# A change to a kernel

A Trainium2 kernel in raw Bass. Each change is traced through the code before it is run; then its result is given, and at the end why.

## The inputs

The reference program's inputs, by name, type and shape:

~~~text
x: float32 [4, 1024, 256]
ctx_1024: float32 [4, 77, 256]
mask_BxS2_ik1: int32 [4, 77]
g_xattn: float32 [2]
g_ffn: float32 [2]
L0_ffn_gate_w: float32 [8, 256]
L0_ffn_gate_b: float32 [8]
L0_ffn_w1: float32 [8, 256, 256]
L0_ffn_b1: float32 [8, 256]
L0_ffn_w3: float32 [8, 256, 256]
L0_ffn_b3: float32 [8, 256]
L0_ffn_w2: float32 [8, 256, 256]
L0_ffn_b2: float32 [8, 256]
L0_ffn_ws1: float32 [512, 256]
L0_ffn_bs1: float32 [512]
L0_ffn_ws3: float32 [512, 256]
L0_ffn_bs3: float32 [512]
L0_ffn_ws2: float32 [256, 512]
L0_ffn_bs2: float32 [256]
L1_xattn_Wq: float32 [256, 16]
L1_xattn_bq: float32 [16]
L1_xattn_Wk: float32 [256, 16]
L1_xattn_bk: float32 [16]
L1_xattn_Wv: float32 [256, 16]
L1_xattn_bv: float32 [16]
L1_xattn_Wo: float32 [256, 256]
L1_xattn_bo: float32 [256]
L1_ffn_w_gate: int32 [768, 256]
L1_ffn_w_up: int32 [768, 256]
L1_ffn_w_down: int32 [256, 768]
~~~

## The kernel

This version passes the check below. Parts that the changes do not touch are left out, as marked.

~~~python
from contextlib import ExitStack
import concourse.bass as bass
from concourse import mybir
B, S, D, KV = 4, 1024, 256, 77
NE, F = 8, 256
SF, LF = 512, 768
DH, NH = 16, 16
P = 128
KD = D // P
T = B * S
GT = 4
NG = T // (P * GT)
# ... lines 13 to 20 left out
P2 = 2 * P
# ... lines 22 to 26 left out
NL = HALVED // GB
EPS = 1e-5
NEG = -1e30
# ... lines 30 to 35 stand in the diff
F32 = mybir.dt.float32
F32R = mybir.dt.float32r
BF16 = mybir.dt.bfloat16
F16 = mybir.dt.float16
I32 = mybir.dt.int32
U32 = mybir.dt.uint32
def flamingo_kernel(nc, i, out):
    ctx = ExitStack()
    with ctx:
        sems = {}
        def sem(name):
            if name not in sems:
                sems[name] = ctx.enter_context(nc.semaphore(name))
            return sems[name]
        start = (nc.sbuf_base + 31) // 32 * 32
        class Area:
            def __init__(self, at, end):
                self.at, self.end = at, end
            def put(self, name, shape, dt):
                n = 1
                for s in shape[1:]:
                    n *= s
                size = (n * (2 if dt in (BF16, F16) else 4) + 31) // 32 * 32
                t = nc.alloc_sbuf_tensor_at(name, shape, dt, offset=self.at).ap()
                self.at += size
                assert self.at <= self.end, (name, self.at, self.end)
                return t
            def put_turned(self, name, shape):
                at = self.at
                plain = self.put(name, shape, F32)
                return plain, Area(at, self.at).put(f"{name}r", shape, F32R)
        top = nc.sbuf_usable_end // 32 * 32
        keep = Area(start, top)
# ... lines 69 to 84 left out
        halfpow = keep.put("halfpow", [P, 8], F32)
        row_of = keep.put("row_of", [3, 3], F32)
        expert_no = keep.put("expert_no", [P, NE], F32)
        expert_row = keep.put("expert_row", [P, NE], F32)
        tile_no = keep.put("tile_no", [NE, NP], F32)
# ... lines 90 to 96 stand in the diff
        cnt_i = keep.put("cnt_i", [NE, 3], I32)
        cnt_f = keep.put("cnt_f", [NE, 2], F32)
        pairs_to = keep.put("pairs_to", [NE, 2], F32)
# ... lines 100 to 108 left out
        padpos = keep.put("padpos", [1, NE], I32)
        rank_base = keep.put("rank_base", [P, NE], BF16)
        pos_all = keep.put("pos_all", [P, NG, 2, GT], F32)
        expert_all = keep.put("expert_all", [P, NG, 2, GT], F32)
        out_row = keep.put("out_row", [P, NG, 2, GT], U32)
        row_shift = keep.put("row_shift", [P, NE], F32)
# ... lines 115 to 125 stand in the diff
        area_s = wa.at
        wsh = wa.put("wsh", [P, 6, 512], F32R)
        wsl = wa.put("wsl", [P, 6, 512], F32R)
        area_b = wa.at
        w1 = Area(area_b, top)
        xin, xinr = zip(*(w1.put_turned(f"xin{p}", [P, GT, D]) for p in range(2)))
        ctxC = w1.put("ctxC", [P, KD, B, KV], F32)
        mean_of = w1.put("mean_of", [P, P], F32)
# ... lines 134 to 170 left out
        w0 = Area(area_b2, top)
# ... lines 172 to 176 left out
        maski = w0.put("maski", [1, B * KV], I32)
        ints = w0.put("ints", [P, P], I32)
        gains_raw = w0.put("gains_raw", [P, 4], F32)
        assert w0.at <= w1.at
        cb = Area(area_b, area_b2)
        b13 = cb.put("b13", [P, NE, 2 * F], F32)
        b2 = cb.put("b2", [P, NE, D], F32)
        c2 = Area(area_b2, top)
        wint = c2.put("wint", [P, 9, 512], F16)
        m4Th = [c2.put(f"m4Th{c}", [P, KD, GT * P], F16) for c in range(GB)]
        m4Tl = [c2.put(f"m4Tl{c}", [P, KD, GT * P], F16) for c in range(GB)]
        cx = Area(area_x, area_y)
        yg = [cx.put(f"yg{p}", [P, 2, D], F32) for p in range(3)]
# ... lines 190 to 197 stand in the diff
        area_c = c2.at
        c2.at = area_c + 8192
        area_e = c2.at
        lnT = [[c2.put(f"lnT0{q}", [P, KD, GT * P], F32R) for q in "hl"]]
        c1 = Area(area_c, area_e)
# ... lines 203 to 205 left out
        w13_size, w2_size = KD * 2 * F * 4, KD * D * 4
        ck = Area(area_a + 6 * w13_size, area_a + NE * w13_size)
# ... lines 208 to 216 left out
        ck2 = Area(area_a + 2 * NE * w13_size + 6 * w2_size, area_a + 2 * NE * w13_size + NE * w2_size)
        wo = ck2.put("wo", [P, KD, D], F32)
        b13r = ck2.put("b13r", [NE, 2 * F], F32)
# ... lines 220 to 254 left out
        bank = ctx.enter_context(nc.psum_tensor("bank", [P, 8, 512], F32))
        xs = nc.dram_tensor("rows_by_expert", [ROWS, D], F32, kind="Internal").ap()
        ys = nc.dram_tensor("expert_out", [NT * P, D], F32, kind="Internal").ap()
        xmid = nc.dram_tensor("x_shared", [T, D], F32, kind="Internal").ap()
# ... lines 259 to 263 left out
        late_rows = nc.dram_tensor("late_rows", [NL, 2, P, KD * GT * P], F32, kind="Internal").ap()
# ... lines 265 to 283 left out
            b = 6 if f == NG else full_pair(f, 2)
            return bank[:, b + h, :].rearrange("p (j d) -> p j d", j=2)
        def last_pair(n, m):
# ... lines 287 to 292 stand in the diff
            return KINDS[u] == "P"
        def tile_slot(u):
            n = KINDS[:u].count(KINDS[u])
            return n if pair(u) else NP + n
# ... lines 297 to 311 left out
        def _(sp):
            def small(dst, src, name="small_in"):
                sp.dma_start(dst, src).then_inc(sem(name), 16)
# ... lines 315 to 318 left out
            def load_expert(e):
                c = e % 3
                sp.wait_ge(sem(f"low_done{c}"), e // 3 + 2)
                src = i["wexp"][bass.ds(e * (3 * P) + 2 * P, P), :]
                sp.dma_start(stage[c], src).then_inc(sem(f"stage_in{c}"), 16)
# ... lines 324 to 327 left out
            def store_late(f):
# ... lines 329 to 331 left out
                for q, part in enumerate((n2Th, n2Tl)):
                    dst = late_rows[f // GB, q].rearrange("p (k n) -> p k n", k=KD)[:, :, here]
                    sp.dma_start(dst, part[:, :, half].bitcast(F32)).then_inc(sem("n2T_out"), 16)
# ... lines 335 to 348 left out
            small(maski, i["mask"].rearrange("b s -> (b s)").unsqueeze(0), "mask_in")
# ... lines 350 to 357 left out
            for dst, src in ((wk.rearrange("p k j -> p (k j)"), "wk"), (wv.rearrange("p k j -> p (k j)"), "wv"),
                             (wqT, "wqT"), (wo.rearrange("p k j -> p (k j)"), "wo"), (bqk, "bqk"), (bvr, "bv")):
                small(dst, i[src], "l1_in")
            small(b13r, i["b13"], "l1_in")
# ... lines 362 to 364 left out
            def step(g, p, load=True):
                if g - 1 < HALVED:
                    store_late(g - 1)
                if g + 1 < NG:
# ... lines 369 to 374 stand in the diff
            load_expert(1)
            step(1, 1)
            sp.wait_ge(sem("filled"), 3)
            small(vo0[96:97, :, :], i["bo"].unsqueeze(1).broadcast_to([1, B, D]), "bo_in")
            for g in range(2, NG):
                step(g, g % 2, load=(g + 2 < NG))
                if g < 6:
                    spare = xs[SPARE + (g - 2) * 2 * P:SPARE + (g - 1) * 2 * P, :].rearrange("(a p) d -> p a d", p=P)
                    small(spare, zeros.unsqueeze(1).broadcast_to([P, 2, D]), "spare_out")
                if g == 5:
                    sp.wait_ge(sem("setup_copied"), 7)
# ... lines 386 to 391 left out
            for e in range(NE):
                row = sp.value_load(padpos[0:1, e:e + 1], min_val=0, max_val=SPARE - P)
                sp.dma_start(xs[bass.ds(row, P), :], zeros).then_inc(sem("pad_out"), 16)
            def rows_of_unit(t, u, which):
                n, at = P2 if pair(u) else P, tile_slot(u)
# ... lines 397 to 402 left out
            def load_tile(u):
                src = rows_of_unit(xs, u, 0)
                if u >= 4:
                    sp.wait_ge(sem("tx_done"), u - 3)
                sp.dma_start(tile_of(xg[u % 4], u), src).then_inc(sem(f"tile_in{u % 4}"), 16)
            def load_weights(u):
                at, c = tile_slot(u), u % 3
                e = sp.value_load(tile_expert[0:1, at:at + 1], min_val=0, max_val=NE - 1)
                src = i["wexp"][bass.ds(e * (3 * P), 2 * P), :].rearrange("(k p) n -> p k n", k=KD)
                if u >= 3:
                    sp.wait_ge(sem("low_done0"), EARLY[0] + u - 2)
                sp.dma_start(wraw[c], src).then_inc(sem(f"stage_in{c}"), 16)
            def store_tile(u):
                dst = rows_of_unit(ys, u, 1)
                sp.wait_ge(sem("y_sum_done"), u + 1)
                sp.dma_start(dst, tile_of(yg[u % 3], u)).then_inc(sem(f"tile_out{u % 3}"), 16)
            sp.wait_ge(sem("l1_out"), 64)
            sp.wait_ge(sem("table_done"), 1)
            load_weights(0)
            sp.wait_ge(sem("table_done"), 3)
# ... lines 423 to 465 left out
            def load_a(b):
                if b >= 3:
                    sp.wait_ge(sem("out_done"), 4 * (b - 2))
                src = xmid[b * S:(b + 1) * S, :].rearrange("(c p j) d -> p c j d", c=GB, p=P)
                sp.dma_start(xa[b % 3], src).then_inc(sem(f"xa_in{b % 2}"), 16)
# ... lines 471 to 494 left out
        def _(pool):
            def chained(ins):
                pool_count[0] += 1
                ins.then_inc(sem("pool_const"), 1)
                pool.wait_ge(sem("pool_const"), pool_count[0])
# ... lines 500 to 519 left out
            def rstd_first(g):
# ... lines 521 to 523 left out
                pool.tensor_scalar(ve[0], mv[0][:, :, 1], EPS, None, ALU.add).then_inc(sem("var0"), 1)
# ... lines 525 to 528 left out
                pool.tensor_tensor(rstd1[g % 2], ve[0], halfpow[:, 0:GT], ALU.pow).then_inc(sem("rstd0"), 1)
            def rstd_second(g):
# ... lines 531 to 533 left out
                pool.tensor_tensor(rstd2, ve[1], halfpow[:, 0:GT], ALU.pow).then_inc(sem("rstd1"), 1)
# ... lines 535 to 537 left out
            def rstd_half(h):
                n = slice(2 * h, 2 * h + 2)
                pool.wait_ge(sem("var1"), 2 * h + 1)
                pool.tensor_tensor(rstd2[:, n], ve[1][:, n], halfpow[:, n], ALU.pow).then_inc(sem("rstd1"), 1)
# ... lines 542 to 544 left out
            def shared_low(c, n):
                pool.wait_ge(sem(f"high_done{c % 3}"), n)
                pool.tensor_tensor(wsl[:, c, :], stage[c % 3], wsh[:, c, :], ALU.subtract).then_inc(sem(f"low_done{c % 3}"), 1)
            def scatter(f, p, ks=(0, 1), tiles=range(GT)):
                pool.wait_ge(sem("pos_done"), f + 1)
                for k in ks:
                    for j in tiles:
                        pool.indirect_dma_start(
                            out=xs, out_offset=bass.IndirectOffsetOnAxis(ap=pos[p][:, k, j:j + 1], axis=0),
                            in_=n2[p][:, j, :], in_offset=None).then_inc(sem(f"scattered{p}"), 16)
            def step(g, p, more=True):
# ... lines 556 to 558 left out
                scatter(f, 1 - p, (0,), first)
                scatter(f, 1 - p, (0,), second)
                if more:
# ... lines 562 to 567 stand in the diff
            rstd_half(0)
            rstd_first(1)
            shared_low(4, 2)
# ... lines 571 to 637 left out
            def rstd3(which, u, used):
# ... lines 639 to 641 left out
                pool.tensor_scalar(ve3[which][:, r_], mv3[which][:, r_, 1], EPS, scaled, ALU.add, ALU.mult).then_inc(sem(f"var{which}"), 1)
# ... lines 643 to 710 left out
            rstd3(0, 6, "n3_done")
            rstd3(0, 7, "n3_done")
            rstd3(1, 6, "n4_done")
# ... lines 714 to 721 stand in the diff
            def expert_high(g):
                if g >= 6:
                    act.wait_ge(sem("setup_copied"), 8)
                    act.wait_ge(sem("l1_out"), 64)
                stage_high(g % 3, w2h[:, g, :], g // 3 + 3)
            def ln2_apply(g, p, tiles=range(GT)):
# ... lines 728 to 730 left out
                for j in tiles:
                    act.activation(n2[p][:, j, :], x1[p][:, j, :], ACT.Identity, bias=nb2[:, j:j + 1],
                                   scale=rstd2[:, j:j + 1]).then_inc(sem("n2_done"), 1)
            def t1_copy(g, banks=(4, 5), ks=range(KD)):
                act.wait_ge(sem("s_done"), halves(g - 1))
                for k in ks:
                    act.wait_ge(sem("t1_done"), KD * g + k + 1)
                    copy(n1T[:, k, :], bank[:, banks[k], :]).then_inc(sem("n1T_done"), 1)
            def t1_copy_half(h):
                act.wait_ge(sem("t1_done"), h + 1)
                copy(n1T[:, :, 2 * h * P:(2 * h + 2) * P], bank[:, 4 + h, :].rearrange("p (k n) -> p k n", k=KD))\
                    .then_inc(sem("n1T_done"), 1)
            def softmax(g, tiles=range(GT)):
# ... lines 744 to 746 left out
                for j in tiles:
                    act.activation(probs[:, j, :], bank[:, 6, j * P:j * P + KV], ACT.Exp, bias=negmax[:, j:j + 1],
                                   scale=rstd1[g % 2][:, j:j + 1], accum_out=psums[:, j:j + 1]).then_inc(sem("probs_done"), 1)
            def softmax_half(h):
                act.wait_ge(sem("negmax_done"), 2 * h + 2)
                for j in range(2 * h, 2 * h + 2):
                    act.activation(probs[:, j, :], bank[:, 6 - 4 * h, (j % 2) * P:(j % 2) * P + KV], ACT.Exp,
                                   bias=negmax[:, j:j + 1], scale=rstd1[0][:, j:j + 1],
                                   accum_out=psums[:, j:j + 1]).then_inc(sem("probs_done"), 1)
            def pt_copy(g):
                act.wait_ge(sem("pv_done"), GT * g)
                act.wait_ge(sem("pt_done"), halves(g))
                copy(probsT, bank[0:KV, 7, :]).then_inc(sem("probsT_done"), 1)
            def pt_copy_half(h):
                act.wait_ge(sem("pt_done"), h + 1)
                copy(probsT[:, 2 * h * P:(2 * h + 2) * P], bank[0:KV, 2 if h else 7, 0:2 * P]).then_inc(sem("probsT_done"), 1)
# ... lines 763 to 769 left out
            def hidden_high(f, m):
# ... lines 771 to 774 left out
                copy(hh[:, m, n], sil[m % 2][:, n]).then_inc(sem("hh_done"), 1)
            def t2_copy(g, ks=range(KD)):
                act.wait_ge(sem("t2_done"), halves(g))
                act.wait_ge(sem("n2T_out"), 32 * min(g, HALVED))
                for k in ks:
                    copy(n2Th[:, k, :], bank[:, 4 + k, :]).then_inc(sem("n2Th_done"), 1)
# ... lines 781 to 784 left out
            def logit_copy(f):
# ... lines 786 to 788 left out
                copy(logitT, bank[0:2 * NE, 7, :]).then_inc(sem("logitT_done"), 1)
# ... lines 790 to 792 left out
            def keys_copy():
                act.wait_ge(sem("setup_mm"), 1)
                act.activation(kT.rearrange("j b s -> j (b s)"), bank[0:DH, 2, 0:B * KV], ACT.Identity, bias=bqk[:, 1:2])\
                    .then_inc(sem("setup_copied"), 1)
                act.activation(vT.rearrange("j b s -> j (b s)"), bank[:, 7, 0:B * KV], ACT.Identity, bias=bvr)\
                    .then_inc(sem("setup_copied"), 1)
            def queries_copy():
                act.wait_ge(sem("setup_mm"), 2)
                for m in range(KD):
                    copy(kq0[:, m, :, :].rearrange("p b s -> p (b s)"), bank[:, piece_bank(2, m), 0:B * KV])\
                        .then_inc(sem("setup_copied"), 1)
                copy(kb0, bank[0:KV, piece_bank(2, 1), 400:400 + B]).then_inc(sem("setup_copied"), 1)
            def outs_copy(h):
                act.wait_ge(sem("setup_mm"), 3 + h)
                act.wait_ge(sem("filled"), 3)
                copy(vo0[0:KV, 2 * h:2 * h + 2, :].rearrange("p b d -> p (b d)"), bank[0:KV, piece_bank(3 + h, 0), :])\
# ... lines 809 to 815 stand in the diff
                silu(f, 0)
                if g > 1:
                    pt_copy(g)
# ... lines 819 to 842 left out
                t2_copy(g, (1,))
                if nxt:
                    softmax(g + 1, first)
# ... lines 846 to 851 stand in the diff
                             (bs13.rearrange("p a m -> p (a m)"), i["bs13"]), (bs2f, i["bs2"].partition_broadcast(3))):
                act.dma_start(dst, src).then_inc(sem("small_in"), 16)
            t1_copy_half(0)
# ... lines 855 to 871 left out
            ln2_apply(0, 0, range(2, GT))
            pt_copy(1)
            t2_copy_half(1)
# ... lines 875 to 885 stand in the diff
            silu(f, 1)
            hidden_high(f, 1)
            silu(f, 2)
            hidden_high(f, 2)
# ... lines 890 to 910 stand in the diff
                    act.wait_ge(sem("hb_done"), tile_slot(u) - NP + 1)
                    act.activation(hb[u % 2][:, 0:F], hb[u % 2][:, 0:F], ACT.Silu).then_inc(sem("silu2_done"), 1)
            def high_of(u):
                if u >= 2:
# ... lines 915 to 921 stand in the diff
            def out_copy(u):
                n = D * (2 if pair(u) else 1)
# ... lines 924 to 926 left out
                copy(yg[u % 3].rearrange("p j d -> p (j d)")[:, 0:n], bank[:, 6 + u % 2, 0:n]).then_inc(sem("y_done"), 1)
            act.wait_ge(sem("table_done"), 3)
# ... lines 929 to 944 left out
            def norm(which, u, src, dst, done, tiles):
                act.wait_ge(sem(f"shift{which}"), which * (NG + 1) + u + 1)
                for j in tiles:
                    m = u % GB * GT + j
                    act.activation(dst[:, j, :], src[:, j, :], ACT.Identity, bias=nb3[which][:, m:m + 1],
                                   scale=rs3[which][:, m:m + 1]).then_inc(sem(done), 1)
# ... lines 951 to 958 left out
            def copy_n3(u, ks=range(KD)):
                if u >= GB:
                    act.wait_ge(sem("s3_done"), u - 1)
                for k in ks:
                    act.wait_ge(sem("t3_done"), KD * u + k + 1)
                    copy(n3T[:, k, u % GB, :], bank[:, 4 + 2 * (u % GB) + k, :]).then_inc(sem("n3T_done"), 1)
            def softmax3(b):
# ... lines 966 to 970 left out
                for c in range(GB):
                    act.activation(attnT[0:KV, c, :], bank[0:KV, 4 + c, :], ACT.Exp, scale=0.25, bias=sbias[:, 1:2],
                                   accum_out=ssum2[:, c:c + 1]).then_inc(sem("attn_done"), 1)
            def copy_n4(u, ks=range(KD)):
# ... lines 975 to 979 left out
                for k in ks:
                    copy(m4Th[u % GB][:, k, :], bank[:, 6 - 2 * (u % GB) + k, :]).then_inc(sem("n4Th_done"), 1)
            def silu3(b, c, m):
# ... lines 983 to 988 left out
                act.activation(sl3[n % 3], bank[:, last_pair(b * GB + c, m), :], ACT.Silu, scale=DEQ / ROW_SCALE).then_inc(sem("sl3_done"), 1)
            def high3(b, c, m):
# ... lines 991 to 996 left out
                copy(g3h[:, m, :], sl3[n % 3]).then_inc(sem("g3h_done"), 1)
# ... lines 998 to 1003 left out
            def late_high(v, m):
# ... lines 1005 to 1007 left out
                copy(lhh[:, m, :], lsil[m % 2]).then_inc(sem("hh_done"), 1)
# ... lines 1009 to 1114 left out
        def _(pe):
# ... lines 1116 to 1146 left out
                    pe.wait_ge(sem("setup_copied"), 2)
# ... lines 1148 to 1150 left out
            def values(g, b, tiles=range(GT)):
                pe.wait_ge(sem("probsT_done"), halves(g))
                pe.wait_ge(sem("n2Tl_done"), KD * g if g > 1 else 1)
                for j in tiles:
                    mm(bank[:, 4 + j // 2, (j % 2) * D:(j % 2 + 1) * D], probsT[:, j * P:(j + 1) * P],
                       ctxr[:, bass.ds(b, 1), :].rearrange("s a d -> s (a d)"), start=True, stop=True).then_inc(sem("pv_done"), 1)
# ... lines 1157 to 1185 left out
            def up(f, m, between=None):
# ... lines 1187 to 1191 left out
                if m == 2 and f <= 5:
                    pe.wait_ge(sem("setup_copied"), (2, 2, 5, 6, 7, 8)[f])
# ... lines 1194 to 1272 left out
            def rank(f):
# ... lines 1274 to 1280 left out
                mm(o, onesb, rank_base.unsqueeze(1).broadcast_to([P, GT, NE]), start=False, stop=True).then_inc(sem("rank_done"), 1)
# ... lines 1282 to 1288 left out
            def queries():
                pe.wait_ge(sem("setup_copied"), 2)
                pe.wait_ge(sem("shared_done"), pairs(2))
                for m in range(KD):
                    mm(bank[:, piece_bank(2, m), 0:B * KV], wqT[:, m * P:(m + 1) * P], kT.rearrange("j b s -> j (b s)"), start=True, stop=True)
                for b in range(B):
                    last = mm(bank[0:KV, piece_bank(2, 1), 400 + b:401 + b], kT[:, b, :], bqk[:, 0:1], start=True, stop=True)
                last.then_inc(sem("setup_mm"), 1)
            def outs(h):
                pe.wait_ge(sem("bias_ready"), 3)
                pe.wait_ge(sem("shared_done"), pairs(3 + h))
                for b in (2 * h, 2 * h + 1):
                    o = bank[0:KV, piece_bank(3 + h, 0), (b % 2) * D:(b % 2 + 1) * D]
                    last = mm(o, vT[:, b, :], wo[:, 0, :], start=True, stop=True)
                last.then_inc(sem("setup_mm"), 1)
# ... lines 1304 to 1309 stand in the diff
            def step(g, b, bn, p, nxt=True):
                f = g - 1
                up(f, 0)
# ... lines 1313 to 1466 left out
                    pe.wait_ge(sem("xTl_done"), u - 1)
# ... lines 1468 to 1478 left out
                pe.wait_ge(sem("low_done0"), EARLY[0] + u + 1)
                pe.wait_ge(sem("xTl_done"), u + 1)
# ... lines 1481 to 1483 left out
                    pe.wait_ge(sem("hb_done"), tile_slot(u - 2) - NP + 1)
# ... lines 1485 to 1508 left out
                pe.wait_ge(sem("hTl_done"), u + 1)
# ... lines 1510 to 1518 left out
            pe.wait_ge(sem("table_done"), 3)
            experts = {0: expert_of(0)}
# ... lines 1521 to 1539 left out
                    pe.wait_ge(sem("hTl_done"), NU)
                    pe.wait_ge(sem("hb_done"), NS)
# ... lines 1542 to 1556 left out
                    pe.wait_ge(sem("xTl_done"), NU)
# ... lines 1558 to 1711 left out
        def _(dve):
            tt, ts, stt, cp = dve.tensor_tensor, dve.tensor_scalar, dve.scalar_tensor_tensor, dve.tensor_copy
            count = [0]
            def chained(ins):
                count[0] += 1
                ins.then_inc(sem("dve_const"), 1)
                dve.wait_ge(sem("dve_const"), count[0])
# ... lines 1719 to 1776 left out
            def residual_half(h):
                dve.wait_ge(sem("pscale_done"), 2 * h + 2)
                dve.wait_ge(sem("pv_done"), 2 * h + 2)
                for j in range(2 * h, 2 * h + 2):
                    stt(x1[0][:, j, :], bank[:, 4 + h, (j % 2) * D:(j % 2 + 1) * D], pscale[:, j:j + 1], xin[0][:, j, :],
                        ALU.mult, ALU.add).then_inc(sem("x1_done"), 1)
            def ln2_stats_half(h):
# ... lines 1784 to 1792 left out
                ts(ve[1][:, n], mv[1][:, n, 1], EPS, None, ALU.add).then_inc(sem("var1"), 1)
                ts(negm[:, n], mv[1][:, n, 0], -1.0, None, ALU.mult).then_inc(sem("var1"), 1)
# ... lines 1795 to 1799 left out
            def residual1(g, p, turns, tiles=range(GT)):
# ... lines 1801 to 1803 left out
                for j in tiles:
                    dve.wait_ge(sem("pv_done"), GT * g + (j // 2 + 1) * 2)
                    stt(x1[p][:, j, :], bank[:, 4 + j // 2, (j % 2) * D:(j % 2 + 1) * D], pscale[:, j:j + 1], xin[p][:, j, :],
                        ALU.mult, ALU.add).then_inc(sem("x1_done"), 1)
# ... lines 1808 to 1814 left out
            def t2_low(g, ks=range(KD)):
                for k in ks:
                    dve.wait_ge(sem("n2Th_done"), KD * g + k + 1)
                    tt(n2Tl[:, k, :], bank[:, 4 + k, :], n2Th[:, k, :], ALU.subtract).then_inc(sem("n2Tl_done"), 1)
# ... lines 1819 to 1831 left out
            def route_a(f):
                dve.wait_ge(sem("gate_done"), f + 1)
                parts = bank[:, 7, 0:2 * GT * NE].rearrange("p (j q e) -> p j q e", j=GT, q=2)
                tt(logit, parts[:, :, 1, :], gbias.unsqueeze(1).broadcast_to([P, GT, NE]), ALU.add).then_inc(sem("logit_done"), 1)
                dve.wait_ge(sem("logit_done"), 2 * f + 1)
                tt(logit, parts[:, :, 0, :], logit, ALU.add).then_inc(sem("logit_done"), 1)
# ... lines 1838 to 1843 left out
            def route_a2(f):
# ... lines 1845 to 1847 left out
                tt(dlog[:, :, NE:NE + 1], top8[:, :, 1:2], m0, ALU.subtract).then_inc(sem("dlog_done"), 1)
            def route_b(f):
                dve.wait_ge(sem("topi_done"), GT * (f + 1))
                for k in range(2):
                    tt(onehot[:, k, :, :], expert_no.unsqueeze(1).broadcast_to([P, GT, NE]),
                       top8i[:, :, k:k + 1].broadcast_to([P, GT, NE]), ALU.is_equal).then_inc(sem("onehot_done"), 1)
# ... lines 1854 to 1857 left out
                tt(routed, onehot[:, 0, :, :], onehot[:, 1, :, :], ALU.add).then_inc(sem("routed_done"), 1)
            def route_c(f):
                dve.wait_ge(sem("elog_done"), f + 1)
                dve.tensor_reduce(esum, elog[:, :, 0:NE], AX.X, ALU.add).then_inc(sem("weights_step"), 1)
                dve.wait_ge(sem("weights_step"), 4 * f + 1)
                dve.reciprocal(esum, esum).then_inc(sem("weights_step"), 1)
                dve.wait_ge(sem("weights_step"), 4 * f + 2)
                ts(gatew[:, 0, :], esum, gains[:, 2:3], None, ALU.mult).then_inc(sem("weights_step"), 1)
# ... lines 1866 to 1870 left out
            def route_d(f):
                dve.wait_ge(sem("rank_done"), f + 1)
                tt(rrow, bank[:, 7, 0:GT * NE].rearrange("p (j e) -> p j e", j=GT),
                   expert_row.unsqueeze(1).broadcast_to([P, GT, NE]), ALU.add).then_inc(sem("rrow_done"), 1)
                dve.tensor_reduce(rsum, routed.rearrange("p j e -> p e j"), AX.X, ALU.add).then_inc(sem("rsum_done"), 1)
            def route_d2(f, p, turns):
# ... lines 1877 to 1880 left out
                tt(rank_base, rank_base, rsum, ALU.add).then_inc(sem("base_done"), 1)
# ... lines 1882 to 1884 left out
                with nc.allow_low_precision(reason="sums of whole numbers below 2^24, converted at the end"):
                    dve.tensor_reduce(pos[p], rsel, AX.X, ALU.add).then_inc(sem("pos_done"), 1)
# ... lines 1887 to 1889 left out
            def step(g, p, nxt=True, more=True):
# ... lines 1891 to 1924 left out
                if g == 2:
                    dve.wait_ge(sem("l1_in"), 16 * 7)
                    tt(wo[:, 0, :], wo[:, 0, :], wo[:, 1, :], ALU.add).then_inc(sem("bias_ready"), 1)
                if g == 3:
                    chained(tt(next_less, ident[0:NE, 1:NE + 1], ident[0:NE, 0:NE], ALU.subtract))
                    chained(ts(next_less[:, NE - 1:NE], next_less[:, NE - 1:NE], -1.0, None, ALU.add))
# ... lines 1931 to 1936 stand in the diff
            chained(dve.memset(barred, 0.0))
            chained(dve.memset(row_of[:, 0:2], 0.0))
            chained(dve.memset(row_of[:, 2:3], 1.0))
# ... lines 1940 to 1943 left out
            for h in range(2):
# ... lines 1945 to 1950 left out
                if h == 0:
                    dve.wait_ge(sem("ctx_mean"), 1)
                    tt(ctxC[:, :, 0, :], ctxT[:, 0, :, :], bank[:, 6, 0:KV].unsqueeze(1).broadcast_to([P, KD, KV]), ALU.subtract)\
                        .then_inc(sem("ctx_centred"), 1)
                    dve.wait_ge(sem("mask_in"), 16)
                    ts(barred[0:1].rearrange("p b s -> p (b s)"), maski, 0.0, NEG, ALU.is_equal, ALU.mult)\
# ... lines 1957 to 1965 left out
            tt(gw[:, :, NE:2 * NE], gwf, gw[:, :, 0:NE], ALU.subtract).then_inc(sem("bias_ready"), 1)
            chained(ts(fgain, gains[:, 3:4], DEQ * DEQ / (ROW_SCALE * HID_SCALE), None, ALU.mult))
            dve.memset(rank_base, 0.0).then_inc(sem("base_done"), 1)
            def shared_bias():
# ... lines 1970 to 1975 left out
                stt(bs2[0:3, :], part[2], row_of[:, 2:3], pick, ALU.mult, ALU.add).then_inc(sem("bias_ready"), 1)
# ... lines 1977 to 1986 left out
            for k in range(KD):
                tt(ctxC[:, k, 1:B, :], ctxT[:, 1:B, k, :], bank[:, 3, 0:(B - 1) * KV].rearrange("p (b s) -> p b s", b=B - 1),
                   ALU.subtract).then_inc(sem("ctx_centred"), 1)
# ... lines 1990 to 2000 left out
            def tile_counts():
                dve.wait_ge(sem("count_mm"), 1)
                tt(padpos, bank[0:1, 7, 8:8 + NE], expert_row[0:1], ALU.add).then_inc(sem("padpos_done"), 1)
# ... lines 2004 to 2007 left out
            def tile_shift():
                dve.wait_ge(sem("tiles_done"), 1)
                ts(shift8, cnt_f[:, 0:1], -float(P), float(RC), ALU.mult, ALU.add).then_inc(sem("ge_done"), 1)
            def split_tiles():
                dve.wait_ge(sem("count_mm"), 2)
                chained(ts(pairs_to, bank[0:NE, 7, 0:2], float(NP), None, ALU.min))
                chained(ts(pair_rows, pairs_to[:, 0:1], pairs_to[:, 1:2], float(P2), ALU.subtract, ALU.mult))
                stt(rest_rows, cnt_f[:, 0:1], float(P), pair_rows, ALU.mult, ALU.subtract).then_inc(sem("tiles_done"), 1)
            def pair_steps():
                ts(ge_in[:, 0:NP], tile_no, pairs_to[:, 0:1], None, ALU.is_ge).then_inc(sem("ge_done"), 1)
                ts(pair_step, pair_rows, -1.0, float(RC), ALU.mult, ALU.add).then_inc(sem("ge_done"), 1)
                dve.wait_ge(sem("tiles_done"), 2)
                chained(tt(rest_gap, row_gap, rest_rows, ALU.subtract))
            def shift_kept():
                dve.wait_ge(sem("count_mm"), 2)
                stt(row_shift, bank[:, 6, 16:16 + NE], float(P), expert_row, ALU.mult, ALU.subtract)\
                    .then_inc(sem("row_shift_done"), 1)
            def single_steps():
                dve.wait_ge(sem("count_mm"), 3)
                cp(rest_to, bank[0:NE, 7, 40:41])
                chained(tt(rest_step[:, 0:1], bank[0:NE, 7, 41:42], rest_gap, ALU.add))
                ts(ge_in[:, NP:NU], tile_no[:, 0:NS], float(P), rest_to, ALU.mult, ALU.is_ge)
                tt(rest_step[:, 1:2], rest_step[:, 0:1], shift8, ALU.subtract).then_inc(sem("ge_done"), 1)
            def tile_tables():
                dve.wait_ge(sem("count_mm"), 4)
                ts(tile_expert, bank[0:1, 7, 64:64 + NU], float(NE - 1), None, ALU.min).then_inc(sem("table_done"), 1)
# ... lines 2034 to 2042 stand in the diff
            hidden_low(f, 0)
            split_tiles()
# ... lines 2045 to 2049 left out
            hidden(f, 2)
            hidden_low(f, 2)
            hidden(f, 3)
# ... lines 2053 to 2081 stand in the diff
                tt(hb[p][:, 0:F], hb[p][:, 0:F], hb[p][:, F:2 * F], ALU.mult).then_inc(sem("hid_done"), 1)
            def hidden_low_of(u):
# ... lines 2084 to 2090 stand in the diff
            dve.wait_ge(sem("setup_copied"), 8)
            dve.wait_ge(sem("table_done"), 3)
            rows_low(0)
# ... lines 2094 to 2113 left out
            def x2(u, ks=(0, 1), tiles=range(GT)):
# ... lines 2115 to 2120 left out
                for k in ks:
                    for j in tiles:
                        if k:
                            dve.wait_ge(sem("x2a_done"), u * GT + j + 1)
                        stt(rows_of(u)[:, j, :], yr[:, c, k, j, :], gate_all[:, u, k, j:j + 1], rows_of(u)[:, j, :],
                            ALU.mult, ALU.add).then_inc(sem("x2b_done" if k else "x2a_done"), 1)
# ... lines 2127 to 2146 left out
            def score_max(b):
# ... lines 2148 to 2155 left out
                tt(sbias[:, 0:1], smax, kbias[:, b:b + 1], ALU.add).then_inc(sem("smax_step"), 1)
                dve.wait_ge(sem("smax_step"), 5 * b + 4)
                stt(sbias[:, 1:2], kbias[:, b:b + 1], 1.0, sbias[:, 0:1], ALU.mult, ALU.subtract).then_inc(sem("smax_step"), 1)
                dve.wait_ge(sem("smax_step"), 5 * b + 5)
                ts(sbias[:, 1:2], sbias[:, 1:2], 0.25, None, ALU.mult).then_inc(sem("sbias_done"), 1)
            def scaled_values(b):
                dve.wait_ge(sem("attn_done"), GB * (b + 1))
                tt(ssum, ssum2[:, 0:1], ssum2[:, 1:2], ALU.add).then_inc(sem("vscale_step"), 1)
                dve.wait_ge(sem("vscale_step"), 3 * b + 1)
                dve.reciprocal(ssum, ssum).then_inc(sem("vscale_step"), 1)
                dve.wait_ge(sem("vscale_step"), 3 * b + 2)
                ts(vscale[0:KV, :], ssum, gains[0:KV, 1:2], None, ALU.mult).then_inc(sem("vscale_step"), 1)
# ... lines 2168 to 2170 left out
                ts(vob, vo[0:97, b, :], vscale, None, ALU.mult).then_inc(sem("vob_done"), 1)
# ... lines 2172 to 2187 left out
            def hidden3(b, c, m):
                n = (b * GB + c) * ML + m
                dve.wait_ge(sem("sl3_done"), n + 1)
                stt(sl3[n % 3], bank[:, last_pair(b * GB + c, m) + 1, :], HID_SCALE, sl3[n % 3], ALU.mult, ALU.mult).then_inc(sem("g3_done"), 1)
            def low3(b, c, m):
                n = (b * GB + c) * ML + m
                dve.wait_ge(sem("g3h_done"), n + 1)
                tt(g3l[:, m, :], sl3[n % 3], g3h[:, m, :], ALU.subtract).then_inc(sem("low3_done"), 1)
# ... lines 2196 to 2212 left out
            def late_low(v, m):
                dve.wait_ge(sem("hh_done"), MS * (NG + v) + m + 1)
                tt(lhl[:, m, :], lsil[m % 2], lhh[:, m, :], ALU.subtract).then_inc(sem("hl_done"), 1)
# ... lines 2216 to 2395 left out
def kernel(**inputs):
# ... lines 2397 to 2406 left out
    wexp = np.stack([np.stack([w13[e, :P], w13[e, P:], slices(w2[e].T)]) for e in range(NE)])
# ... lines 2408 to 2443 left out
~~~

## The check

Each version is built for the chip and then run in the instruction-level simulator with its race detector on. The run must end, and the outputs must be finite and agree with the reference within bounds. A version can fail by a data race, a semaphore race, a deadlock, NaN or inf, wrong values, a read of memory that it has not written, or a refusal by the build. The simulator fills memory that was never written with NaN and refuses most reads of bytes that still belong to an earlier tile.

## Change 1, to the kernel above

~~~diff
--- before.py
+++ after.py
@@ -30,6 +30,9 @@
 DEQ = 1.0 / 127.0
 ROW_SCALE = 2.0 ** 11
 HID_SCALE = 2.0 ** -19
+LARGEST = 2.0 ** 15 / 16
+SMALLEST = 1e-30
+EXPONENT = 0x7F800000
 ALU = mybir.AluOpType
 ACT = mybir.ActivationFunctionType
 AX = mybir.AxisListType
@@ -90,7 +93,8 @@
         base_no = keep.put("base_no", [1, NU], F32)
         next_less = keep.put("next_less", [NE, NE], F32)
         row_gap = keep.put("row_gap", [NE, 1], F32)
-        b13c = keep.put("b13c", [P, 4, NE], F32)
+        b13c = keep.put("b13c", [P, 5, NE], F32)
+        wsum = b13c[:, 4, :]
         incl = keep.put("incl", [NE, NE], F32)
         excl = keep.put("excl", [NE, NE], F32)
         zeros = keep.put("zeros", [P, D], F32)
@@ -115,11 +119,18 @@
         gate_all = keep.put("gate_all", [P, NG, 2, GT], F32)
         tile_expert = keep.put("tile_expert", [1, NU], I32)
         tile_row = keep.put("tile_row", [1, 2, NU], I32)
+        wsq = keep.put("wsq", [P, NE], F32)
+        wpow = keep.put("wpow", [P, NE], F32)
+        wpow_i = Area(keep.at - NE * 4, keep.at).put("wpow_i", [P, NE], I32)
+        wscale = keep.put("wscale", [P, NE], F32)
+        unscale = keep.put("unscale", [P, NE], F32)
+        b3c = keep.put("b3c", [P, 2, NE], F32)
         area_a = keep.at
+        early = Area(area_a, top).put("early", [P, 2, KD, 2 * F], F32)
         wa = Area(area_a, top)
         wraw = [wa.put(f"wraw{p}", [P, KD, 2 * F], F32) for p in range(3)]
-        wph = [wa.put(f"wph{p}", [P, KD, 2 * F], F32R) for p in range(2)]
-        wpl = [wa.put(f"wpl{p}", [P, KD, 2 * F], F32R) for p in range(2)]
+        wph = [wa.put(f"wph{p}", [P, KD, 2 * F], F16) for p in range(2)]
+        wpl = [wa.put(f"wpl{p}", [P, KD, 2 * F], F16) for p in range(2)]
         wa.at = area_a + 2 * NE * KD * 2 * F * 4
         w2h = wa.put("w2h", [P, NE, KD * D], F32R)
         w2l = wa.put("w2l", [P, NE, KD * D], F32R)
@@ -190,8 +201,8 @@
         ct = Area(area_a + 8 * KD * 2 * F * 4, area_a + (2 * NE - 1) * KD * 2 * F * 4)
         xgr = [ct.put(f"xg{p}", [P, 2, D], F32R) for p in range(4)]
         xg = [t.bitcast(F32) for t in xgr]
-        xTh = [ct.put(f"xTh{p}", [P, KD * P2], F32R) for p in range(2)]
-        xTl = [ct.put(f"xTl{p}", [P, KD * P2], F32R) for p in range(2)]
+        xTh = [ct.put(f"xTh{p}", [P, KD * P2], F16) for p in range(2)]
+        xTl = [ct.put(f"xTl{p}", [P, KD * P2], F16) for p in range(2)]
         hb, hbr = zip(*(ct.put_turned(f"hb{p}", [P, 2 * F]) for p in range(2)))
         hTh = [ct.put(f"hTh{p}", [P, KD * P2], F32R) for p in range(2)]
         hTl = [ct.put(f"hTl{p}", [P, KD * P2], F32R) for p in range(2)]
@@ -287,6 +298,8 @@
             return 2 * ((n + m) % 2)
         def piece_bank(f, n):
             return (2 * (f % 2) + 2 + n) % 4
+        def early_of(g):
+            return range(g - 1, g) if g < 5 else range(2 * g - 6, 2 * g - 4) if g < 7 else range(0)
         def halves(g):
             return g + 2
         def pair(u):
@@ -369,6 +382,11 @@
                     load_expert(g + 1)
                 if load:
                     load_x(g + 2, p)
+                for at, e in enumerate(early_of(g)):
+                    if early_of(g)[0]:
+                        sp.wait_ge(sem("norm_step"), early_of(g)[0])
+                    src = i["wexp"][e * (3 * P):e * (3 * P) + 2 * P, :].rearrange("(k p) n -> p k n", k=KD)
+                    sp.dma_start(early[:, at], src).then_inc(sem("early_in"), 16)
                 store_mid(g - 1, 1 - p)
             load_x(2, 0)
             load_expert(0)
@@ -562,6 +580,11 @@
                     rstd_first(g + 2)
                 scatter(f, 1 - p, (1,), first)
                 scatter(f, 1 - p, (1,), second)
+                if g == 6:
+                    pool.wait_ge(sem("setup_copied"), 8)
+                    pool.tensor_scalar(wpow, wsum, SMALLEST, None, ALU.max).then_inc(sem("norm_step"), 1)
+                    pool.wait_ge(sem("norm_step"), NE + 1)
+                    pool.tensor_tensor(wpow, wpow, halfpow[:, 0:NE], ALU.pow).then_inc(sem("norm_step"), 1)
             rstd_first(0)
             shared_low(0, 1)
             shared_low(1, 1)
@@ -714,8 +737,8 @@
             rstd3(1, 7, "n4_done")
         @block.scalar
         def _(act):
-            def copy(dst, src):
-                return act.activation(dst, src, ACT.Copy)
+            def copy(dst, src, scale=1.0):
+                return act.activation(dst, src, ACT.Copy, scale=scale)
             def stage_high(c, dst, n):
                 act.wait_ge(sem(f"stage_in{c}"), 16 * n)
                 copy(dst, stage[c]).then_inc(sem(f"high_done{c}"), 1)
@@ -809,7 +832,7 @@
                     .then_inc(sem("setup_copied"), 1)
             def biases_copy():
                 act.wait_ge(sem("setup_mm"), 5)
-                copy(b13c.rearrange("p m e -> p (m e)"), bank[:, piece_bank(5, 0), 0:4 * NE]).then_inc(sem("setup_copied"), 1)
+                copy(b13c.rearrange("p m e -> p (m e)"), bank[:, piece_bank(5, 0), 0:5 * NE]).then_inc(sem("setup_copied"), 1)
             def step(g, p, nxt=True):
                 f = g - 1
                 first, second = range(2), range(2, GT)
@@ -846,6 +869,10 @@
                 if nxt:
                     softmax(g + 1, second)
                 expert_high(g)
+                for at, e in enumerate(early_of(g)):
+                    act.wait_ge(sem("early_in"), 16 * (early_of(g)[-1] + 1))
+                    w = early[:, at].rearrange("p k n -> p (k n)")
+                    act.activation(w, w, ACT.Square, accum_out=wsq[:, e:e + 1]).then_inc(sem("norm_step"), 1)
             for dst, src in ((gains_raw[:, 0:2], i["g_xattn"].partition_broadcast(P)),
                              (gains_raw[:, 2:4], i["g_ffn"].partition_broadcast(P)),
                              (gbias, i["gate_b"].partition_broadcast(P)), (gwf.rearrange("p k e -> p (k e)"), i["gate_w"]),
@@ -875,11 +902,16 @@
             for g in range(1, NG):
                 step(g, g % 2, nxt=(g + 1 < NG))
             f = NG - 1
+            experts = {}
+            def scale_of(table, e):
+                return table[:, bass.ds(e, 1)]
             def weights_high(u):
+                at = tile_slot(u)
+                experts[u] = act.value_load(tile_expert[0:1, at:at + 1], min_val=0, max_val=NE - 1)
                 act.wait_ge(sem(f"stage_in{u % 3}"), 16 * (EARLY[u % 3] + u // 3 + 1))
                 if u >= 2:
                     act.wait_ge(sem("hm_done"), u - 1)
-                copy(wph[u % 2], wraw[u % 3]).then_inc(sem("high_done0"), 1)
+                copy(wph[u % 2], wraw[u % 3], scale_of(wscale, experts[u])).then_inc(sem("high_done0"), 1)
             logit_copy(f)
             silu(f, 0)
             hidden_high(f, 0)
@@ -890,21 +922,22 @@
             silu(f, 3)
             route_exp(f)
             hidden_high(f, 3)
+            act.wait_ge(sem("table_done"), 1)
+            act.wait_ge(sem("norm_step"), NE + 4)
             weights_high(0)
             def rows_high(u):
                 n = KD * (P2 if pair(u) else P)
                 act.wait_ge(sem("tx_done"), u + 1)
-                copy(xTh[u % 2][:, 0:n], bank[:, 4 + u % 2, 0:n]).then_inc(sem("xTh_done"), 1)
+                copy(xTh[u % 2][:, 0:n], bank[:, 4 + u % 2, 0:n], ROW_SCALE).then_inc(sem("xTh_done"), 1)
             def silu_of(u):
                 if pair(u):
-                    at = tile_slot(u)
-                    e = act.value_load(tile_expert[0:1, at:at + 1], min_val=0, max_val=NE - 1)
+                    at, e = tile_slot(u), experts[u]
                     act.wait_ge(sem("ha_done"), at + 1)
                     if u >= 2:
                         act.wait_ge(sem("hTl_done"), u - 1)
                     for m in range(2):
                         n = slice(m * P2, (m + 1) * P2)
-                        act.activation(hb[u % 2][:, n], bank[:, 2 * (u % 2), n], ACT.Silu,
+                        act.activation(hb[u % 2][:, n], bank[:, 2 * (u % 2), n], ACT.Silu, scale=scale_of(unscale, e),
                                        bias=b13c[:, m:m + 1, bass.ds(e, 1)].rearrange("p m e -> p (m e)"))\
                             .then_inc(sem("silu2_done"), 1)
                 else:
@@ -915,7 +948,7 @@
                     act.wait_ge(sem("y_mm_done"), u - 1)
                 if pair(u):
                     act.wait_ge(sem("h2_done"), 2 * (tile_slot(u) + 1))
-                    copy(hTh[u % 2], hb[u % 2]).then_inc(sem("hTh_done"), 1)
+                    copy(hTh[u % 2], hb[u % 2], scale_of(unscale, experts[u])).then_inc(sem("hTh_done"), 1)
                 else:
                     act.wait_ge(sem("th_done"), tile_slot(u) - NP + 1)
                     copy(hTh[u % 2][:, 0:KD * P], bank[:, 6 + u % 2, KD * P:2 * KD * P]).then_inc(sem("hTh_done"), 1)
@@ -1304,6 +1337,8 @@
             def biases():
                 pe.wait_ge(sem("l1_in"), 16 * 7)
                 pe.wait_ge(sem("shared_done"), pairs(5))
+                pe.wait_ge(sem("norm_step"), NE)
+                mm(bank[:, piece_bank(5, 0), 4 * NE:5 * NE], mean_of, wsq, start=True, stop=True)
                 for m in range(4):
                     last = pe.transpose(bank[:, piece_bank(5, 0), m * NE:(m + 1) * NE], b13r[:, m * P:(m + 1) * P], ident[0:NE, 0:NE])
                 last.then_inc(sem("setup_mm"), 1)
@@ -1931,6 +1966,14 @@
                     chained(ts(row_gap, ident[0:NE, NE - 1:NE], float(NP * P2), float(RC), ALU.mult, ALU.add))
                     chained(ts(base_no[0:1, 0:NP], tile_no[0:1, :], float(P2), None, ALU.mult))
                     chained(ts(base_no[0:1, NP:NU], tile_no[0:1, 0:NS], float(P), None, ALU.mult))
+                if g == 7:
+                    dve.wait_ge(sem("norm_step"), NE + 2)
+                    chained(ts(wpow_i, wpow_i, EXPONENT, None, ALU.bitwise_and))
+                    chained(ts(wscale, wpow, LARGEST, None, ALU.mult))
+                    chained(ts(wpow, wscale, ROW_SCALE, None, ALU.mult))
+                    dve.reciprocal(unscale, wpow).then_inc(sem("norm_step"), 1)
+                    stt(b3c, b13c[:, 2:4, :], ROW_SCALE, wscale.unsqueeze(1).broadcast_to([P, 2, NE]), ALU.mult, ALU.mult)\
+                        .then_inc(sem("norm_step"), 1)
             chained(dve.memset(ones3, 0.0))
             chained(dve.memset(ones3[0:3, :], 1.0))
             chained(dve.memset(bs2, 0.0))
@@ -2034,9 +2077,15 @@
                 for q in range(2):
                     tt(tile_row[0:1, q, :], bank[0:1, 7, 128 + 64 * q:128 + 64 * q + NU], base_no, ALU.add)\
                         .then_inc(sem("table_done"), 1)
+            experts = {}
+            def scale_of(table, e):
+                return table[:, bass.ds(e, 1)]
             def weights_low(u):
+                at = tile_slot(u)
+                experts[u] = dve.value_load(tile_expert[0:1, at:at + 1], min_val=0, max_val=NE - 1)
                 dve.wait_ge(sem("high_done0"), EARLY[0] + u + 1)
-                tt(wpl[u % 2], wraw[u % 3], wph[u % 2], ALU.subtract).then_inc(sem("low_done0"), 1)
+                stt(wpl[u % 2], wraw[u % 3], scale_of(wscale, experts[u]), wph[u % 2], ALU.mult, ALU.subtract)\
+                    .then_inc(sem("low_done0"), 1)
             hidden(f, 0)
             tile_counts()
             tile_shift()
@@ -2053,29 +2102,31 @@
             hidden_low(f, 3)
             shift_kept()
             route_c(f)
+            dve.wait_ge(sem("table_done"), 1)
+            dve.wait_ge(sem("norm_step"), NE + 4)
             weights_low(0)
             shared_out(f, 1, (0,))
             shared_out(f, 1, (1,))
             def rows_low(u):
                 n = KD * (P2 if pair(u) else P)
                 dve.wait_ge(sem("xTh_done"), u + 1)
-                tt(xTl[u % 2][:, 0:n], bank[:, 4 + u % 2, 0:n], xTh[u % 2][:, 0:n], ALU.subtract).then_inc(sem("xTl_done"), 1)
+                stt(xTl[u % 2][:, 0:n], bank[:, 4 + u % 2, 0:n], ROW_SCALE, xTh[u % 2][:, 0:n], ALU.mult, ALU.subtract)\
+                    .then_inc(sem("xTl_done"), 1)
             def gated(u):
-                at, p = tile_slot(u), u % 2
-                e = dve.value_load(tile_expert[0:1, at:at + 1], min_val=0, max_val=NE - 1)
+                e, p = experts[u], u % 2
                 dve.wait_ge(sem("hm_done"), u + 1)
                 if pair(u):
                     for m in range(2):
                         n = slice(m * P2, (m + 1) * P2)
                         dve.wait_ge(sem("silu2_done"), silus(u) + m + 1)
                         stt(hb[p][:, n], bank[:, 2 * p + 1, n],
-                            b13c[:, 2 + m:3 + m, bass.ds(e, 1)].rearrange("p m e -> p (m e)"), hb[p][:, n], ALU.add, ALU.mult)\
+                            b3c[:, m:m + 1, bass.ds(e, 1)].rearrange("p m e -> p (m e)"), hb[p][:, n], ALU.add, ALU.mult)\
                             .then_inc(sem("h2_done"), 1)
                 else:
                     if u >= 2:
                         dve.wait_ge(sem("hTl_done"), u - 1)
-                    tt(hb[p], bank[:, 2 * p, :], b13[:, bass.ds(e, 1), :].rearrange("p a n -> p (a n)"), ALU.add)\
-                        .then_inc(sem("hb_done"), 1)
+                    stt(hb[p], bank[:, 2 * p, :], scale_of(unscale, e), b13[:, bass.ds(e, 1), :].rearrange("p a n -> p (a n)"),
+                        ALU.mult, ALU.add).then_inc(sem("hb_done"), 1)
             def gated_single(u):
                 p = u % 2
                 dve.wait_ge(sem("silu2_done"), silus(u) + 1)
@@ -2084,7 +2135,7 @@
                 p = u % 2
                 dve.wait_ge(sem("hTh_done"), u + 1)
                 if pair(u):
-                    tt(hTl[p], hb[p], hTh[p], ALU.subtract).then_inc(sem("hTl_done"), 1)
+                    stt(hTl[p], hb[p], scale_of(unscale, experts[u]), hTh[p], ALU.mult, ALU.subtract).then_inc(sem("hTl_done"), 1)
                 else:
                     tt(hTl[p][:, 0:KD * P], bank[:, 6 + p, KD * P:2 * KD * P], hTh[p][:, 0:KD * P], ALU.subtract)\
                         .then_inc(sem("hTl_done"), 1)
~~~

### Trace

1. The diff, hunk by hunk.
 - Constants: LARGEST 2048, SMALLEST, EXPONENT.
 - `b13c` grows to 5 rows, with `wsum` as row 4.
 - New keep tensors: `wsq`, `wpow`, the alias `wpow_i`, `wscale`, `unscale`, `b3c`. `early` is overlaid at `area_a`. `wph`/`wpl` become F16.
 - `xTh`/`xTl` become F16.
 - `early_of(g)` maps steps to experts.
 - SP step: DMAs into `early`, waits on `norm_step`, increments `early_in`.
 - Pool step 6: max and pow on `wpow`, around `setup_copied` 8 and `norm_step`.
 - ACT `copy` takes a scale; `biases_copy` reads 5*NE columns.
 - ACT step: Squares with `accum_out` into `wsq` after `expert_high(g)`.
 - ACT `weights_high`, `rows_high`, `silu_of`, `high_of` use scales and `experts`.
 - PE `biases`: wait `norm_step` NE, plus one matmul into columns 32..39.
 - DVE step 7: mask, scales, reciprocal, `b3c`.
 - DVE `weights_low`, `rows_low`, `gated`, `hidden_low_of` become scaled `stt`.

2. Sizes of the keep tensors. `wsq`, `wpow`, `wscale` and `unscale` take 8*4 = 32 bytes each, `b3c` takes 64, and `b13c` goes from 128 to 160. The growth is 224 bytes; the total cannot be formed because many keep lines are left out. `wpow_i` starts at `keep.at - 32` straight after `wpow`, so it covers exactly `wpow`'s bytes and ends at `keep.at`; the assert holds.

3. The area at `area_a`. One weight slot is 2*512*4 = 4096 bytes. `early` takes 8192, under `wraw[0]` and `wraw[1]`. With F16, `wph` and `wpl` occupy 12288..20480, below the `ck` start at 6*4096 = 24576. Does `load_weights(0)` overwrite `early` too soon? It follows `sp.wait_ge(sem("table_done"), 1)`, raised by DVE in `tile_tables`, after its step 7 wait on `norm_step` NE+2, which comes after all Squares. That wait orders the reuse.

4. `early_of` by hand, with NG = 4096/512 = 8 and steps 1 to 7: g=1 → {0}, g=2 → {1}, g=3 → {2}, g=4 → {3}, g=5 → {4,5}, g=6 → {6,7}, g=7 → empty. Eight experts are covered. After ACT's step 5 `norm_step` is at most 6; it gets 7 and 8 only from ACT's step 6.

5. SP's reuse of `early`. At g=2 it waits `norm_step` 1, at g=5 it waits 4, at g=6 it waits 6, so each write comes after the prior Square. ACT waits `early_in` 16*(last+1): 16 at g=1, 96 at g=5, 128 at g=6. Only the full count of everything issued so far meets each wait, so two DMAs in flight on one semaphore do no harm; the Trainium skill's page on DMA says an intermediate count proves nothing, and none is used here.

6. Who produces `setup_copied` 8? ACT's `keys_copy` gives 2, `queries_copy` gives KD+1 = 3, `outs_copy` gives 1 per half, and `biases_copy` gives 1. The PE table `(2, 2, 5, 6, 7, 8)[f]` agrees: 5 after queries, 6 and 7 after the outs, 8 after the biases. So the eighth increment is `biases_copy`, which waits `act.wait_ge(sem("setup_mm"), 5)`; the fifth `setup_mm` is the `last` of PE's `biases()` (keys 1, queries 1, outs 2, biases 1).

7. Now the added PE wait. `biases()` holds `pe.wait_ge(sem("norm_step"), NE)`, that is 8, before its matmul and its transposes. So `setup_mm` 5, and hence `setup_copied` 8, needs the Squares of experts 6 and 7.

8. Where are those Squares on ACT's in-order queue? In `step(6)` the order is `softmax(g + 1, second)`, `expert_high(g)`, then the new loop. `expert_high(6)` has `if g >= 6: act.wait_ge(sem("setup_copied"), 8)`. So ACT halts there with `norm_step` at 6 and never issues the Squares of 6 and 7. The chain is: ACT at `setup_copied` 8 → `biases_copy` → `setup_mm` 5 → PE at `norm_step` 8 → Squares behind the halted ACT wait.

9. Can any other increment supply 7 and 8 on `norm_step`? Pool's first is behind `pool.wait_ge(sem("setup_copied"), 8)`; Pool's second is behind NE+1; DVE's two are behind NE+2. All lie after the same point. Could `biases_copy` sit in ACT's program where PE has not waited? Its call is left out, but wherever it stands it needs `setup_mm` 5, which PE raises only after the new wait. If the call comes earlier than `expert_high(6)`, ACT halts at that call instead, still before the Squares of 6 and 7.

10. A second cycle confirms it on PE. `up(5, 2)` waits `setup_copied` 8 in PE's step 6, and its own queue needs `biases` before it. PE therefore halts no later than step 6, short of any later work.

11. Remaining places. The Pool pow and max operands are all in SBUF; `halfpow[:, 0:NE]` has 8 columns, matching [P, 8]. DVE's `wpow_i` mask comes after NE+2, and the `chained` waits order the mask, `wscale` and the rescaled `wpow` before their DVE readers in step 7. `weights_high(0)` waits `table_done` 1 before `value_load` and `norm_step` NE+4 before it uses `wscale`. `experts[u]` is set in `weights_high(u)`; the call order for later u is left out. The matmul's columns 32..39 and the transposes' 0..31 share a bank on one engine with no accumulation, so a cleared bit loses nothing. None of this is reached.

12. Weighing. The cycle of steps 7 to 9 rests on printed waits and increments and does not depend on timing; it strikes in step 6, before the new scales are used. No printed operand gives the build a reason to refuse. The forecast is a deadlock: ACT waits for `setup_copied` 8 while PE waits for `norm_step` 8.

Verdict before the run: it deadlocks (chance of passing: 4 in 100).

### Result

The version deadlocked.

~~~text
DeadlockException: Deadlock detected!
simulate(): machine quiescent with 32 timeline(s) still parked — deadlock:
  core 0 I-12943: parked on SemWait { wait: SyncWait { sync_type: semaphore, id: 196, ant_name: Some("pv_done"), wait_mode: sem_ge_imm, wait_value: Some(26), wait_reg: None }, receive_overhead_ns: 7 }
  core 0 I-2743: parked on SemWait { wait: SyncWait { sync_type: semaphore, id: 166, ant_name: Some("var1"), wait_mode: sem_ge_imm, wait_value: Some(15), wait_reg: None }, receive_overhead_ns: 8 }
  core 0 I-385: parked on SemWait { wait: SyncWait { sync_type: semaphore, id: 118, ant_name: Some("shared_done"), wait_mode: sem_ge_imm, wait_value: Some(6), wait_reg: None }, receive_overhead_ns: 0 }
  core 0 I-4290: parked on SemWait { wait: SyncWait { sync_type: semaphore, id: 194, ant_name: Some("setup_mm"), wait_mode: sem_ge_imm, wait_value: Some(5), wait_reg: None }, receive_overhead_ns: 8 }
  core 0 I-7410: parked on SemWait { wait: SyncWait { sync_type: semaphore, id: 122, ant_name: Some("norm_step"), wait_mode: sem_ge_imm, wait_value: Some(8), wait_reg: None }, receive_overhead_ns: 29 }
[cut]
~~~

## Why change 1 failed

Another version passed the same check. Against the failing version:

~~~diff
--- before.py
+++ after.py
@@ -121,7 +121,6 @@
         tile_row = keep.put("tile_row", [1, 2, NU], I32)
         wsq = keep.put("wsq", [P, NE], F32)
         wpow = keep.put("wpow", [P, NE], F32)
-        wpow_i = Area(keep.at - NE * 4, keep.at).put("wpow_i", [P, NE], I32)
         wscale = keep.put("wscale", [P, NE], F32)
         unscale = keep.put("unscale", [P, NE], F32)
         b3c = keep.put("b3c", [P, 2, NE], F32)
@@ -299,7 +298,7 @@
         def piece_bank(f, n):
             return (2 * (f % 2) + 2 + n) % 4
         def early_of(g):
-            return range(g - 1, g) if g < 5 else range(2 * g - 6, 2 * g - 4) if g < 7 else range(0)
+            return range(g - 1, g) if g < 3 else range(2 * g - 4, 2 * g - 2) if g < 6 else range(0)
         def halves(g):
             return g + 2
         def pair(u):
@@ -1968,7 +1967,7 @@
                     chained(ts(base_no[0:1, NP:NU], tile_no[0:1, 0:NS], float(P), None, ALU.mult))
                 if g == 7:
                     dve.wait_ge(sem("norm_step"), NE + 2)
-                    chained(ts(wpow_i, wpow_i, EXPONENT, None, ALU.bitwise_and))
+                    chained(ts(wpow.bitcast(I32), wpow.bitcast(I32), EXPONENT, None, ALU.bitwise_and))
                     chained(ts(wscale, wpow, LARGEST, None, ALU.mult))
                     chained(ts(wpow, wscale, ROW_SCALE, None, ALU.mult))
                     dve.reciprocal(unscale, wpow).then_inc(sem("norm_step"), 1)
~~~

The Squares of experts 6 and 7 were placed behind something they must precede. In the failing version `early_of` gives {0}, {1}, {2}, {3}, {4, 5}, {6, 7} for g = 1 to 6, so `norm_step` is 6 after ACT's step 5. The last two Squares come after `expert_high(g)` at the end of ACT's step 6. PE's `biases()` gained `pe.wait_ge(sem("norm_step"), NE)`, and I-7410 is parked at 8. Without `biases()`, `setup_mm` stays at 4. I-4290 is parked at 5, the wait printed in `biases_copy`, likely ACT in step 6.

That call must precede `expert_high(6)`, which needs the `setup_copied` 8 that `biases_copy` completes. The wait `pv_done` 26 = 4*6 + 2 also fits g = 6. The other waits shown are likely downstream.

The repair's new `early_of` gives {0}, {1}, {2, 3}, {4, 5}, {6, 7} for g = 1 to 5, so all eight Squares precede ACT's step 6. This cures the cycle.

The deciding rule comes from the code: a queue halted at a wait cannot issue the increment behind it. The Trainium skill's page on debugging hangs lists unsatisfiable semaphore waits as a cause, so a chip would hang too (not run).

The trace in hindsight. The forecast was right. Steps 7 to 9 decided it: PE needs `norm_step` 8, ACT holds the last two Squares, and no other engine can supply them.

Step 8's "So ACT halts there" is false. `expert_high(6)` is never reached: ACT itself produces `setup_copied` 8 through `biases_copy`, so that call comes first, and the message shows `setup_mm` 5. Step 9 had allowed for this place. Step 12's "ACT waits for `setup_copied` 8" is false likewise; the wait is `setup_mm` 5. Step 10's "second cycle" is false: it is the same missing `setup_mm` 5, and PE is parked at `norm_step` 8.

The call site of `biases_copy` is left out. The result settles step 9's doubt. The passing version lacks the cycle.

To carry over. When a wait for the last of a set of results is added to one engine, find the step that produces the last of them on its in-order queue, and check that no earlier wait in that queue depends on the waiting instruction.
